# A change to a kernel

A Trainium2 kernel in raw Bass. Each change is traced through the code before it is run; then its result is given, and at the end why.

## The inputs

From the reference program:

~~~python
kernel_name = 'mk_adj_ffn_d1_adj_r2_d765d9'
_drawn_inputs = setup_inputs
def setup_inputs(seed: int=0):
    np.random.seed(seed)
    _w = jnp.asarray
    def _rec_inputs():
        import jax
        import jax.numpy as jnp
        _gk = jax.random.key(seed)
        x = -0.0002928 + 1 * jax.random.normal(jax.random.fold_in(_gk, 1), (4096, 256), jnp.float32)
        _w = (1.0 + jnp.arange(4096, dtype=jnp.float32)) ** (-0.5)
        _w = _w / _w.mean()
        _pij = jnp.clip(0.00195312 * _w[:, None] * _w[None, :], 0.0, 1.0)
        _a = jax.random.uniform(jax.random.fold_in(_gk, 2), (4096, 4096)) < _pij
        _a = jnp.logical_or(_a, jnp.swapaxes(_a, -1, -2))
        _af = _a.astype(jnp.float32)
        adj = _af
        return (x, adj)
    x, adj = _rec_inputs()
    def _L0_gnn_setup():
        import jax, jax.numpy as jnp
        import numpy as np
        AVG_DEG = 32
        key = jax.random.key(seed)
        k1, k2, k3 = jax.random.split(key, 3)
        N, D_IN, D_OUT = (4096, 256, 256)
        x = jax.random.normal(k1, (N, D_IN), dtype=jnp.float32)
        u = jax.random.uniform(k2, (N, N), dtype=jnp.float32)
        A = (u < AVG_DEG / (2.0 * N)).astype(jnp.float32)
        A = A + A.T
        A = jnp.clip(A, 0.0, 1.0) * (1.0 - jnp.eye(N, dtype=jnp.float32))
        W = jax.random.normal(k3, (D_OUT, D_IN), dtype=jnp.float32) * (1.0 / np.sqrt(D_IN))
        b = jnp.zeros((D_OUT,), dtype=jnp.float32)
        return {'x': x, 'A': A, 'W': W, 'b': b}
    _L0_gnn_all = _L0_gnn_setup()
    _L0_gnn_in = {k: v for k, v in _L0_gnn_all.items() if k in ('W', 'b')}
    del _L0_gnn_all
    def _L0_ffn_setup():
        import jax, jax.numpy as jnp
        import numpy as np
        B, S, H, E, K = (8, 2048, 256, 8, 2)
        key = jax.random.key(seed)
        ks = jax.random.split(key, 7)
        s_h = 1.0 / np.sqrt(H)
        s_2h = 1.0 / np.sqrt(2 * H)
        return {'x': jax.random.normal(ks[0], (B, S, H), dtype=jnp.float32), 'gate_w': jax.random.uniform(ks[1], (H, E), minval=-s_h, maxval=s_h, dtype=jnp.float32), 'gate_b': jax.random.uniform(ks[2], (E,), minval=-s_h, maxval=s_h, dtype=jnp.float32), 'w1': jax.random.uniform(ks[3], (E, H, 2 * H), minval=-s_h, maxval=s_h, dtype=jnp.float32), 'b1': jax.random.uniform(ks[4], (E, 2 * H), minval=-s_h, maxval=s_h, dtype=jnp.float32), 'w2': jax.random.uniform(ks[5], (E, 2 * H, H), minval=-s_2h, maxval=s_2h, dtype=jnp.float32), 'b2': jax.random.uniform(ks[6], (E, H), minval=-s_2h, maxval=s_2h, dtype=jnp.float32)}
    _L0_ffn_all = _L0_ffn_setup()
    _L0_ffn_in = {k: v for k, v in _L0_ffn_all.items() if k in ('gate_w', 'gate_b', 'w1', 'b1', 'w2', 'b2')}
    del _L0_ffn_all
    return {'x': x, 'adj': adj, 'L0_gnn_W': _L0_gnn_in['W'], 'L0_gnn_b': _L0_gnn_in['b'], 'L0_ffn_gate_w': _L0_ffn_in['gate_w'], 'L0_ffn_gate_b': _L0_ffn_in['gate_b'], 'L0_ffn_w1': _L0_ffn_in['w1'], 'L0_ffn_b1': _L0_ffn_in['b1'], 'L0_ffn_w2': _L0_ffn_in['w2'], 'L0_ffn_b2': _L0_ffn_in['b2']}
def setup_inputs(seed=0):
    import zlib
    import numpy as np
    out = dict(_drawn_inputs(seed))
    spreads = {'L0_gnn_b': (0.0, 0.1)}
    factors = {'L0_ffn_b1': 5.489, 'L0_ffn_b2': 3.118}
    for name, (base, spread) in spreads.items():
        noise = np.random.default_rng([zlib.crc32(name.encode()), seed]).standard_normal(out[name].shape)
        drawn = base * np.exp(spread * noise) if base else spread * noise
        out[name] = jnp.asarray(drawn.astype(out[name].dtype))
    for name, factor in factors.items():
        out[name] = (out[name] * factor).astype(out[name].dtype)
    return out
~~~

## The kernel

This version passes the check below. Parts that the changes do not touch are left out, as marked.

~~~python
from contextlib import ExitStack
import concourse.bass as bass
from concourse import mybir
N, D = 4096, 256
E, F = 8, 512
P = 128
SB = 512
NSB = N // SB
NT = N // P
TPS = SB // P
KD = D // P
KF = F // P
# ... lines 13 to 16 left out
STAGES = 7
F_STAGES = 4
PSUM_GROUPS = 3
XS_SCALE = 128.0
# ... lines 21 to 26 stand in the diff
W = D + 2
C_IOTA_E = P
C_IOTA_T = C_IOTA_E + E
C_BEFORE = C_IOTA_T + MT
C_TOKEN = C_BEFORE + E * E
NCONST = C_TOKEN + NT + 2
UNROLL = 8
TURNS = (MT - 3) // UNROLL
# ... lines 35 to 45 left out
def timeline():
# ... lines 47 to 54 left out
    timed += [(count_time, 3, ("count", 0)), (arrive[-1] + 8.0, 3, ("down", 0)), (arrive[-1] + 16.0, 3, ("down", 1))]
    now, piece, counted = 0.0, 0, False
    scaled = [0.0] * NSB
    for b in range(NSB):
        for g, (step, i, half, c0, c1) in enumerate(groups):
            if step != b:
                continue
            while piece < PIECES and (piece < PPS * (b + 1) or arrive[piece] <= now):
                now = max(now, arrive[piece]) + 0.3
                tensor.append(("piece", piece))
                piece += 1
                if piece % PPS == 0:
                    timed.append((now, 1, ("prep", piece // PPS - 1)))
                    scaled[piece // PPS - 1] = now + 4.5
            if piece == PIECES and now > count_time and not counted:
                counted = True
                tensor.append(("count", 0))
                timed.append((now + 1.0, 3, ("flag", 0)))
            tensor.append(("group", g))
            now = max(now, scaled[b]) + 1.75 * (c1 - c0)
            timed.append((now, 2, ("group", g)))
    last = [g for g, k in enumerate(groups) if k[0] == NSB - 1]
    tensor = [event for event in tensor if event not in [("group", g) for g in last]]
    timed = [event for _, _, event in sorted(timed) if event not in [("group", g) for g in last]]
    return groups, tensor, timed
def ending():
    order = []
# ... lines 82 to 91 stand in the diff
    ALU = mybir.AluOpType
    ACT = mybir.ActivationFunctionType
    AXX = mybir.AxisListType.X
    groups, tensor_order, vector_order = timeline()
# ... lines 96 to 100 left out
    with ctx:
        def sb(name, shape, dt):
            return ctx.enter_context(nc.sbuf_tensor(name, shape, dt))
        def sem(name):
            return ctx.enter_context(nc.semaphore(name))
        feats = sb("feats", [P, NSB, TPS * D], f32)
        xs = sb("xs", [P, NT, 2, D], f16)
        pool_words = sb("pool_words", [P, nslots * SB + NT * W - NT * D], f32)
# ... lines 109 to 115 left out
        inexact = sb("inexact", [P, 1], i32)
# ... lines 117 to 129 left out
        wT = sb("wT", [P, KD, D], f32)
        bias_rows = sb("bias_rows", [P, D], f32)
# ... lines 132 to 134 left out
        blank = sb("blank", [P, 2, W], f32)
        con = sb("con", [P, NCONST], f32)
        earlier = sb("earlier", [P, P], bf16)
        all_ones = sb("all_ones", [P, P], bf16)
# ... lines 139 to 144 stand in the diff
        ends = sb("ends", [P, E], f32)
        over = scratch[:, :].bitcast(bf16)[:, 0:MT * E].rearrange("p (t e) -> p t e", e=E)
        owner = sb("owner", [P, MT], f32)
        slot_f = sb("slot_f", [P, TOP, NT], f32)
        top_gap = sb("top_gap", [P, NT], f32)
        exp_gap = sb("exp_gap", [P, NT], f32)
        denom = sb("denom", [P, NT], f32)
        slot_of = sb("slot_of", [P, TOP, NT], u32)
        pair_w = sb("pair_w", [P, TOP, NT], f32)
        tile_e = sb("tile_e", [P, -(-MT // 8) * 8], i32)
# ... lines 155 to 158 left out
        rows_out = pool_words[:, 32 * SB:32 * SB + NT * W].rearrange("p (t w) -> p t w", w=W)
# ... lines 160 to 162 left out
        top8 = stage[:, 0, NT * E:2 * NT * E].rearrange("p (t e) -> p t e", e=E)
        idx8 = stage[:, 0, 2 * NT * E:3 * NT * E].bitcast(u32).rearrange("p (t e) -> p t e", e=E)
        rank = stage[:, 0, 3 * NT * E:4 * NT * E].rearrange("p (t e) -> p t e", e=E)
        mask = stage[:, 1, 0:TOP * NT * E].rearrange("p (r t e) -> p r t e", r=TOP, e=E)
        picked = stage[:, 1, TOP * NT * E:(TOP + 1) * NT * E].rearrange("p (t e) -> p t e", e=E)
        x_again = [stage[:, 2 + n, :].rearrange("p (t d) -> p t d", d=D) for n in range(2)]
# ... lines 169 to 171 left out
        b2_rows = feats_words[:, 0:E * D].rearrange("p (e d) -> p e d", e=E)
        y_sb = feats_words[:, E * D:E * D + 4 * D].rearrange("p (r s d) -> p r s d", r=2, s=2)
        sorted_in = feats_words[:, E * D + 4 * D:E * D + 4 * D + RING * 2 * W].rearrange("p (r s w) -> p r s w", r=RING, s=2)
        xT_parts = xs_words[:, 0:2 * KD * ROWS].bitcast(f16).rearrange("p (r s k n) -> p r s k n", r=2, s=2, k=KD)
        h_sb = xs_words[:, 1024:1024 + 2 * KF * ROWS].rearrange("p (r k n) -> p r k n", r=2, k=KF)
        h_parts = xs_words[:, 3072:3072 + 2 * KF * ROWS].bitcast(f16).rearrange("p (r s k n) -> p r s k n", r=2, s=2, k=KF)
# ... lines 178 to 181 left out
        banks = [ctx.enter_context(nc.psum_tensor(f"bank{n}", [P, 512], f32)) for n in range(6)]
# ... lines 183 to 220 left out
        rows_zeroed = sem("rows_zeroed")
# ... lines 222 to 235 left out
        turned_out = sem("turned_out")
        gate_done = sem("gate_done")
        logits_read = sem("logits_read")
        masks_ready = sem("masks_ready")
# ... lines 240 to 245 stand in the diff
        consts_cast = sem("consts_cast")
        scattered_first = [sem(f"scattered_first{n}") for n in range(NSB)]
        meta_ready = sem("meta_ready")
        second_weights = sem("second_weights")
# ... lines 250 to 267 left out
        feats_rows = feats[:, :, :].rearrange("p b (t d) -> p (b t) d", d=D)
# ... lines 269 to 272 left out
        def wait_evacuated(eng, g):
            if g in firsts:
                eng.wait_ge(first_stored, firsts.index(g) + 1)
            else:
                eng.wait_ge(rest_added, rests.index(g) + 1)
# ... lines 278 to 334 left out
        def f_scale(dve):
            links = [0]
            def link(ins):
                links[0] += 1
                ins.then_inc(f_chain, 1)
                dve.wait_ge(f_chain, links[0])
# ... lines 341 to 346 left out
            with dve.Fori(0, NSB) as b:
                dve.wait_ge(f_piece_used, b * PPS + (F_STAGES + PPS))
                nc.vector.tensor_scalar(deg[:, bass.ds(b * TPS, TPS)], degree[0][:, 0:TPS], 1.0, None,
                                        ALU.add).then_inc(f_deg_read, 1)
# ... lines 351 to 358 left out
            nc.vector.tensor_scalar(v, mv[:, :, 1], EPS, None, ALU.add).then_inc(f_pow_safe, 1)
# ... lines 360 to 418 left out
        def _(sp):
# ... lines 420 to 438 left out
            for k in range(NSB):
                sp.wait_ge(scattered_first[k], 16 * TPS)
# ... lines 441 to 455 left out
        def _(pool):
# ... lines 457 to 462 left out
            nc.gpsimd.affine_select(out=ident[:, :], in_=ident[:, :], compare_op=ALU.not_equal, fill=1.0,
                                    base=0, pattern=[[-1, P]], channel_multiplier=1).then_inc(ident_made, 1)
            pool.wait_ge(ident_made, 5)
            for kind, n in vector_order:
                if kind == "piece" and diag_pieces(n + 1) > diag_pieces(n):
                    adj_arrived(pool, n)
                    first = n % PPS * PIECE_TILES % TPS * P
                    for t in range(PIECE_TILES):
                        part = stage[:, n % STAGES, t * SB + first + t * P:t * SB + first + (t + 1) * P]
                        last = nc.gpsimd.tensor_tensor(part, part, ident[:, :], ALU.add)
                    last.then_inc(diag_added, 1)
                if kind == "piece" and on_pool(n):
# ... lines 475 to 478 left out
                    nc.gpsimd.tensor_tensor(unequal[:, done % 2, :], stage[:, n % STAGES, :], a8_piece(n),
                                            ALU.subtract).then_inc(piece_compared, 1)
                if kind == "prep":
# ... lines 482 to 484 left out
                if kind == "down" and n == 0:
# ... lines 486 to 490 left out
            with pool.If(is_inexact(pool)):
                f_power(pool)
            def power(n, width):
# ... lines 494 to 511 stand in the diff
                        out=out[:, :],
                        out_offset=bass.IndirectOffsetOnAxis(ap=sorted_in[:, slot, s, D + 1:D + 2].bitcast(u32), axis=0),
                        in_=y_sb[:, parity, s, :], in_offset=None, compute_op=ALU.add).then_inc(added, 16)
# ... lines 515 to 524 left out
            for tile in range(TURNS * UNROLL + 1, MT):
# ... lines 526 to 529 left out
            pool.wait_ge(added, 32 * MT)
        @block.scalar
        def _(act):
            def sum_difference(n):
                done = sum(on_pool(k) for k in range(n))
                act.wait_ge(piece_compared, done + 1)
                part = unequal[:, done % 2, :]
                nc.scalar.activation(part, part, ACT.Abs, accum_out=mism[:, n:n + 1]).then_inc(difference_summed, 1)
            def load_x_again(k):
                act.dma_start(x_again[k % 2], x_tiles[:, ORDER[k] * TPS:(ORDER[k] + 1) * TPS, :]).then_inc(x_again_in[k % 2], 16)
            def store_first(g):
                _, i, half, _, _ = groups[g]
                act.wait_ge(group_done, g + 1)
                nc.scalar.activation(feats_cols[:, i, half, :], banks[g % PSUM_GROUPS][:, :],
# ... lines 544 to 570 left out
            act.dma_start(x_sorted.rearrange("(n p s) w -> p n (s w)", p=P, s=2),
                          blank[:, :, :].rearrange("p s w -> p (s w)").unsqueeze(1).to_broadcast([P, MT, 2 * W])
                          ).then_inc(rows_zeroed, 16)
            act.dma_start(out[N:N + ROWS, :].rearrange("(s p) d -> p s d", p=P), blank[:, :, 0:D]).then_inc(out_sent, 16)
# ... lines 575 to 582 left out
            for kind, k in ending():
                if kind == "groups":
# ... lines 585 to 587 left out
                elif kind == "z":
# ... lines 589 to 593 left out
                elif kind == "t":
                    act.wait_ge(turned, k + 1)
                    if k:
                        act.wait_ge(gate_done, k)
                    for half in range(KD):
# ... lines 599 to 606 stand in the diff
                                     ACT.Copy, scale=W_SCALE).then_inc(w2_high, 1)
            def xT_high_part(n, parity):
                act.wait_ge(tile_turned, n + 1)
                act.wait_ge(h_summed, n - 1 + AHEAD)
                nc.scalar.activation(xT_parts[:, parity, 0].rearrange("p k n -> p (k n)"), degree[parity][:, :],
                                     ACT.Copy).then_inc(xT_high, 1)
            def relu(n, parity, e):
                act.wait_ge(h_summed, n + 1 + AHEAD)
                act.wait_ge(h_low, n - 1 + AHEAD)
                for f in range(KF):
                    last = nc.scalar.activation(
                        h_sb[:, parity, f, :], banks[2 * parity + f // 2][:, f % 2 * ROWS:(f % 2 + 1) * ROWS], ACT.Relu,
                        bias=b1_cols[:, bass.ds(e, 1), f:f + 1].rearrange("p a b -> p (a b)"), scale=1.0 / W_SCALE)
                last.then_inc(h_relu, 1)
            def weight_rows(n, parity, slot):
                act.wait_ge(y_ready, n + 1 + AHEAD)
                for s in range(2):
                    last = nc.scalar.activation(y_sb[:, parity, s, :], y_sb[:, parity, s, :], ACT.Copy,
                                                scale=sorted_in[:, slot, s, D:D + 1])
# ... lines 626 to 637 left out
            for n in range(TURNS * UNROLL, MT):
                if n + 2 < MT:
# ... lines 640 to 644 left out
        def _(dve):
            links = [0]
            def link(ins):
                links[0] += 1
                ins.then_inc(chain, 1)
                dve.wait_ge(chain, links[0])
# ... lines 651 to 655 left out
            def add_group(n):
# ... lines 657 to 662 left out
                if rests.index(n):
                    dve.wait_ge(rest_added, rests.index(n))
                nc.vector.tensor_tensor(feats_cols[:, i, half, :], feats_cols[:, i, half, :],
                                        banks[n % PSUM_GROUPS][:, :], ALU.add).then_inc(rest_added, 1)
            def linear_and_norm(k):
# ... lines 668 to 670 left out
                tiles = [feats_rows[:, i * TPS + j, :] for j in range(TPS)]
                for j in range(TPS):
                    last = nc.vector.scalar_tensor_tensor(
                        out=tiles[j], in0=degree[j // 2][:, j % 2 * D:(j % 2 + 1) * D],
                        scalar=dis_down[:, i * TPS + j:i * TPS + j + 1], in1=bias_rows[:, :], op0=ALU.mult, op1=ALU.add)
                link(last)
                for j in range(TPS):
                    last = nc.vector.scalar_tensor_tensor(out=tiles[j], in0=tiles[j], scalar=0.0, in1=x_again[k % 2][:, j, :],
                                                          op0=ALU.max, op1=ALU.add)
                last.then_inc(z_used, 1)
                dve.wait_ge(z_used, k + 1)
                for j in range(TPS):
                    last = nc.vector.bn_stats(stats_z[:, j, :], tiles[j])
                link(last)
                for j in range(TPS):
                    last = nc.vector.bn_aggr(mv_z[:, j, :], stats_z[:, j, :])
                link(last)
                v, t, u, y = (newton_z[:, n, 0:TPS] for n in range(4))
                nc.vector.tensor_scalar(v, mv_z[:, :, 1], EPS, None, ALU.add).then_inc(norm_safe, 1)
# ... lines 690 to 694 left out
                for j in range(TPS):
                    last = nc.vector.tensor_scalar(normed(k)[:, j, :], tiles[j], mv_z[:, j, 0:1], newton_z[:, 3, j:j + 1],
                                                   ALU.subtract, ALU.mult)
                last.then_inc(normed_ready, 1)
            def top_two(k):
                dve.wait_ge(gate_done, k + 1)
                rows = slice(k * TPS, (k + 1) * TPS)
                nc.vector.tensor_tensor(logits[:, rows, :], banks[3][:, 0:TPS * E].rearrange("p (t e) -> p t e", e=E),
                                        gate_bias[:, :].unsqueeze(1).to_broadcast([P, TPS, E]),
                                        ALU.add).then_inc(logits_read, 1)
                dve.wait_ge(logits_read, k + 1)
                for t in range(rows.start, rows.stop):
                    last = nc.vector.max(top8[:, t, :], logits[:, t, :])
                link(last)
# ... lines 709 to 751 stand in the diff
                    if n:
                        dve.wait_ge(xs_ready, n)
                    for k in range(TPS):
                        last = nc.vector.bn_stats(stats[:, k, :], feats_rows[:, n * TPS + k, :])
                    link(last)
                    for k in range(TPS):
                        last = nc.vector.bn_aggr(mv[:, n * TPS + k, :], stats[:, k, :])
                    link(last)
                    cols = slice(n * TPS, (n + 1) * TPS)
                    link(nc.vector.tensor_scalar(var[:, cols], mv[:, cols, 1], EPS, XS_SCALE ** -2, ALU.add, ALU.mult))
                elif kind == "piece":
# ... lines 763 to 767 left out
                    nc.vector.scalar_tensor_tensor(
                        out=scratch[:, :].bitcast(mybir.dt.uint8), in0=stage[:, n % STAGES, :], scalar=1.0, in1=a8_piece(n),
                        op0=ALU.mult, op1=ALU.not_equal, accum_out=mism[:, n:n + 1]).then_inc(piece_checked, 1)
                elif kind == "prep":
                    dve.wait_ge(deg_summed, PPS * (n + 1))
                    cols = slice(n * TPS, (n + 1) * TPS)
                    v, y = newton[:, 0, :], newton[:, 3, :]
                    nc.vector.tensor_copy(deg[:, cols], degree[n % 2][:, 0:TPS]).then_inc(deg_read, 1)
                    dve.wait_ge(deg_read, n + 1)
                    nc.vector.scalar_tensor_tensor(out=v, in0=deg[:, cols], scalar=DEG_FLOOR, in1=var[:, cols],
                                                   op0=ALU.max, op1=ALU.mult).then_inc(deg_safe, 1)
# ... lines 779 to 781 left out
                    link(nc.vector.scalar_tensor_tensor(out=rscale[:, cols], in0=deg[:, cols], scalar=0.0, in1=y,
                                                        op0=ALU.is_gt, op1=ALU.mult))
# ... lines 784 to 786 left out
                    link(last)
                    rows = feats_rows[:, cols, :]
                    link(nc.vector.tensor_copy(xs[:, cols, 0, :], rows))
                    nc.vector.tensor_tensor(xs[:, cols, 1, :], rows, xs[:, cols, 0, :],
                                            ALU.subtract).then_inc(xs_ready, 1)
                elif kind == "count":
                    dve.wait_ge(piece_checked, sum(not on_pool(m) for m in range(PIECES)))
                    dve.wait_ge(difference_summed, sum(on_pool(m) for m in range(PIECES)))
                    link(nc.vector.tensor_scalar(mism[:, :], mism[:, :], 0.0, None, ALU.not_equal))
                    nc.vector.tensor_reduce(found[:, :], mism[:, :], AXX, ALU.add).then_inc(found_ready, 1)
                elif kind == "flag":
                    dve.wait_ge(found_summed, 1)
                    nc.vector.tensor_copy(inexact[0:1, :], banks[5][0:1, 0:1]).then_inc(inexact_ready, 1)
                elif kind == "down" and n == 0:
                    nc.vector.tensor_scalar(newton_z[:, 0, :], deg[:, :], DEG_FLOOR, XS_SCALE ** 2, ALU.max,
                                            ALU.mult).then_inc(down_safe, 1)
                elif kind == "down":
# ... lines 804 to 806 left out
                    nc.vector.scalar_tensor_tensor(out=dis_down[:, :], in0=deg[:, :], scalar=0.0, in1=newton_z[:, 3, :],
                                                   op0=ALU.is_gt, op1=ALU.mult).then_inc(down_ready, 1)
                    dve.wait_ge(down_ready, 1)
                elif kind == "group" and n in rests:
# ... lines 811 to 814 left out
            nc.vector.tensor_copy(earlier[:, :], con[:, 0:P]).then_inc(consts_cast, 1)
            nc.vector.memset(all_ones[:, :], 1.0).then_inc(consts_cast, 1)
            dve.wait_ge(zeros_made, 1)
            nc.vector.tensor_copy(blank[:, :, D + 1].bitcast(i32), con[:, C_TOKEN + NT:C_TOKEN + NT + 2]).then_inc(consts_cast, 1)
            for e in range(E):
                dve.wait_ge(w1_high, e + 1)
# ... lines 821 to 826 stand in the diff
            for kind, k in ending():
                if kind == "groups":
                    for g in last_groups[k]:
                        if g in rests:
                            add_group(g)
                elif kind == "z":
                    linear_and_norm(k)
# ... lines 834 to 850 stand in the diff
                                        xT_parts[:, parity, 0].rearrange("p k n -> p (k n)"),
                                        ALU.subtract).then_inc(xT_low, 1)
            def split_hidden(n, parity):
                dve.wait_ge(h_relu, n + 1)
# ... lines 855 to 857 left out
                nc.vector.tensor_tensor(h_parts[:, parity, 1], h_sb[:, parity], h_parts[:, parity, 0],
                                        ALU.subtract).then_inc(h_low, 1)
            def expert_out(n, parity, e):
                dve.wait_ge(y_summed, n + 1 + AHEAD)
                dve.wait_ge(landed, n + LANDED)
                for s in range(2):
                    last = nc.vector.scalar_tensor_tensor(
                        out=y_sb[:, parity, s, :], in0=banks[4 + parity][:, s * D:(s + 1) * D], scalar=1.0 / W_SCALE,
                        in1=b2_rows[:, bass.ds(e, 1), :].rearrange("p a d -> p (a d)"), op0=ALU.mult, op1=ALU.add)
# ... lines 867 to 880 left out
            for n in range(TURNS * UNROLL, MT):
                if n + 2 < MT:
                    xT_low_part(n + 2, n % 2)
                if n + 1 < MT:
# ... lines 885 to 887 left out
        def _(pe):
            def product_group(n):
# ... lines 890 to 893 left out
                tiles = range(c0 * TPS, c1 * TPS)
# ... lines 895 to 902 left out
            for kind, n in tensor_order:
                if kind == "piece":
# ... lines 905 to 908 left out
                    for k in range(PIECE_TILES):
                        for i in range(TPS):
                            last = nc.tensor.matmul(
                                degree[b % 2][:, i:i + 1], a8_piece(n)[:, k * SB + i * P:k * SB + (i + 1) * P], ones8[:, :],
                                start=(p == 0 and k == 0 and i == 0), stop=(p == PPS - 1 and k == PIECE_TILES - 1),
                                skip_group_check=True)
# ... lines 915 to 925 left out
            for kind, k in ending():
                if kind == "groups":
                    for g in last_groups[k]:
                        product_group(g)
                elif kind == "z":
# ... lines 931 to 937 left out
                    for j in range(TPS):
                        for half in range(KD):
                            last = nc.tensor.matmul(degree[j // 2][:, j % 2 * D:(j % 2 + 1) * D],
# ... lines 941 to 943 left out
                elif kind == "t":
# ... lines 945 to 947 left out
                    for half in range(KD):
                        for j in range(TPS):
                            last = nc.tensor.transpose(banks[4 + half][:, j * P:(j + 1) * P],
                                                       normed(k)[:, j, half * P:(half + 1) * P], ident[:, :])
                    last.then_inc(turned, 1)
                elif kind == "g":
# ... lines 954 to 976 stand in the diff
                for half in range(KD):
                    for s in range(2):
                        last = nc.tensor.transpose(degree[parity][:, half * ROWS + s * P:half * ROWS + (s + 1) * P],
                                                   sorted_in[:, slot, s, half * P:(half + 1) * P], ident[:, :])
                last.then_inc(tile_turned, 1)
            def hidden(n, parity, e):
                pe.wait_ge(xT_low, n + 1)
                for f in range(KF):
                    for half in range(KD):
                        for x_part, w_part in ((0, 0), (1, 0), (0, 1)):
                            last = nc.tensor.matmul(
                                banks[2 * parity + f // 2][:, f % 2 * ROWS:(f % 2 + 1) * ROWS],
# ... lines 989 to 992 left out
            def down(n, parity, e):
                pe.wait_ge(h_low, n + 1 + AHEAD)
                pe.wait_ge(y_ready, n - 1 + AHEAD)
                for s in range(2):
                    for f in range(KF):
                        for h_part, w_part in ((0, 0), (0, 1), (1, 0)):
                            last = nc.tensor.matmul(
                                banks[4 + parity][:, s * D:(s + 1) * D], h_parts[:, parity, h_part, f, s * P:(s + 1) * P],
                                w2s[:, bass.ds(e, 1), w_part, f, :].rearrange("p a n -> p (a n)"),
# ... lines 1002 to 1008 stand in the diff
            turn_rows(1, 1, 16, 1)
            hidden(0, 0, expert_of(pe, 0))
            with pe.Fori(0, TURNS) as turn:
                es = experts_of(pe, turn * UNROLL, UNROLL + 1, "pe")
# ... lines 1013 to 1017 left out
            for n in range(TURNS * UNROLL, MT):
                if n + 2 < MT:
                    turn_rows(n + 2, (n + 2) % RING, 16 * ((n + 2) // RING + 1), n % 2)
                if n + 1 < MT:
                    hidden(n + 1, (n + 1) % 2, expert_of(pe, n + 1))
                down(n, n % 2, expert_of(pe, n))
def kernel(x, adj, L0_gnn_W, L0_gnn_b, L0_ffn_gate_w, L0_ffn_gate_b, L0_ffn_w1, L0_ffn_b1, L0_ffn_w2, L0_ffn_b2):
# ... lines 1025 to 1028 left out
    arrays = {
        "x": np.ascontiguousarray(x), "adj_pieces": pieces.reshape(PIECES, P, PIECE),
        "gnn_wT": np.ascontiguousarray(np.asarray(L0_gnn_W).T), "gnn_b": np.ascontiguousarray(L0_gnn_b).reshape(1, D),
        "gate_w": np.ascontiguousarray(L0_ffn_gate_w), "gate_b": np.ascontiguousarray(L0_ffn_gate_b).reshape(1, E),
        "w1": np.ascontiguousarray(L0_ffn_w1), "b1": np.ascontiguousarray(np.asarray(L0_ffn_b1).reshape(E, KF, P).transpose(2, 0, 1)),
        "w2": np.ascontiguousarray(L0_ffn_w2), "b2": np.ascontiguousarray(L0_ffn_b2).reshape(E * D),
    }
    con = np.zeros((P, NCONST), np.float32)
    con[:, 0:P] = np.triu(np.ones((P, P)), 1)
    con[:, C_IOTA_E:C_IOTA_E + E] = np.arange(E)
    con[:, C_IOTA_T:C_IOTA_T + MT] = np.arange(MT)
    con[:, C_BEFORE:C_BEFORE + E * E] = ROWS * np.tril(np.ones((E, E)), -1).reshape(-1)
    tiles = [i * TPS + j for i in ORDER for j in range(TPS)] + [NT, NT + 1]
# ... lines 1042 to 1044 left out
    ins = [nc.dram_tensor(name, a.shape, mybir.dt.from_np(a.dtype), kind="ExternalInput").ap()
# ... lines 1046 to 1050 left out
~~~

## The check

Each version is built for the chip and then run in the instruction-level simulator with its race detector on. The run must end, and the outputs must be finite and agree with the reference within bounds. A version can fail by a data race, a semaphore race, a deadlock, NaN or inf, wrong values, a read of memory that it has not written, or a refusal by the build. The simulator fills memory that was never written with NaN and refuses most reads of bytes that still belong to an earlier tile.

## Change 1, to the kernel above

~~~diff
--- before.py
+++ after.py
@@ -21,6 +21,7 @@
 W_SCALE = 64.0
 EPS = 1e-5
 ORDER = [NSB - 1] + list(range(NSB - 1))
+PART_ENDS = (4, 8)
 TOP = 2
 ROWS = 2 * P
 MT = N * TOP // ROWS + E - 1
@@ -82,10 +83,14 @@
     for k in range(NSB + 3):
         if k < NSB:
             order.append(("groups", k))
-        for kind, lag in (("z", 1), ("t", 2), ("g", 3)):
-            if 0 <= k - lag < NSB:
+        for kind, lag in (("z", 1), ("route", 3), ("t", 2), ("g", 3)):
+            if kind == "route" and k - lag in PART_ENDS:
+                order.append((kind, PART_ENDS.index(k - lag)))
+            elif kind != "route" and 0 <= k - lag < NSB:
                 order.append((kind, k - lag))
-    return order + [("route", 0)]
+    return order + [("route", len(PART_ENDS) - 1)]
+def tiles_of(part):
+    return range(PART_ENDS[part - 1] * TPS if part else 0, PART_ENDS[part] * TPS)
 def build(nc, x, adj_pieces, gnn_wT, gnn_b, gate_w, gate_b, w1, b1, w2, b2, consts, out):
     f32, f16, f8, bf16 = mybir.dt.float32, mybir.dt.float16, mybir.dt.float8e4, mybir.dt.bfloat16
     i32, u32 = mybir.dt.int32, mybir.dt.uint32
@@ -139,6 +144,14 @@
         mask_sum = sb("mask_sum", [P, NT, E], bf16)
         idxf = sb("idxf", [P, TOP, NT], f32)
         counts_i = sb("counts_i", [P, 2, E], i32)
+        total = sb("total", [P, E], f32)
+        room = sb("room", [P, E], f32)
+        offset = sb("offset", [P, E], f32)
+        rows_used = sb("rows_used", [P, 1], f32)
+        ended = sb("ended", [P, MT], f32)
+        ended_i = sb("ended_i", [P, MT], i32)
+        shift = sb("shift", [P, E], f32)
+        grown = sb("grown", [P, E], f32)
         tiles_f = sb("tiles_f", [P, E], f32)
         prod8 = sb("prod8", [P, E, E], f32)
         base = sb("base", [P, E], f32)
@@ -240,6 +253,7 @@
         ranked = sem("ranked")
         rank_read = sem("rank_read")
         slots_ready = sem("slots_ready")
+        tiles_known = sem("tiles_known")
         gap_ready = sem("gap_ready")
         exp_ready = sem("exp_ready")
         pair_w_ready = sem("pair_w_ready")
@@ -494,18 +508,31 @@
                 pool.wait_ge(norm_safe, n + 1)
                 nc.gpsimd.tensor_tensor(newton_z[:, 3, 0:width], newton_z[:, 0, 0:width], minus_half[:, 0:width],
                                         ALU.pow).then_inc(norm_pow, 1)
-            for k in range(NSB):
-                power(k, TPS)
-            pool.wait_ge(rows_zeroed, 16)
-            pool.wait_ge(slots_ready, 1)
-            pool.wait_ge(meta_ready, 2)
-            for r in range(TOP):
-                for t in range(NT):
+            def scatter(part, r, tiles):
+                if r == 0 and tiles[0] == tiles_of(part)[0]:
+                    pool.wait_ge(rows_zeroed, 16)
+                    pool.wait_ge(slots_ready, part + 1)
+                    pool.wait_ge(meta_ready, 2 * part + 2)
+                for t in tiles:
                     if r and t % TPS == 0:
+                        pool.wait_ge(scattered_first[t // TPS], 16 * TPS)
+                        nc.gpsimd.tensor_copy(rows_out[:, t:t + TPS, D], pair_w[:, 1, t:t + TPS]).then_inc(second_weights, 1)
                         pool.wait_ge(second_weights, t // TPS + 1)
                     nc.gpsimd.indirect_dma_start(
                         out=x_sorted[:, :], out_offset=bass.IndirectOffsetOnAxis(ap=slot_of[:, r, t:t + 1], axis=0),
                         in_=rows_out[:, t, :], in_offset=None).then_inc(scattered if r else scattered_first[t // TPS], 16)
+            powered = 0
+            for part in range(len(PART_ENDS)):
+                while powered < min(NSB, PART_ENDS[part] + 3):
+                    power(powered, TPS)
+                    powered += 1
+                for r in range(TOP):
+                    tiles = tiles_of(part)
+                    for start in range(tiles.start, tiles.stop, 2 * TPS):
+                        scatter(part, r, tiles[start - tiles.start:start - tiles.start + 2 * TPS])
+                        if powered < NSB:
+                            power(powered, TPS)
+                            powered += 1
             def add_rows(parity, slot):
                 for s in range(2):
                     nc.gpsimd.indirect_dma_start(
@@ -599,8 +626,9 @@
                         last = nc.scalar.activation(xT_gate[:, half, :], banks[4 + half][:, :], ACT.Copy)
                     last.then_inc(turned_out, 1)
                 elif kind == "route":
+                    cols = slice(tiles_of(k).start, tiles_of(k).stop)
                     act.wait_ge(gap_ready, k + 1)
-                    nc.scalar.activation(exp_gap[:, :], top_gap[:, :], ACT.Exp).then_inc(exp_ready, 1)
+                    nc.scalar.activation(exp_gap[:, cols], top_gap[:, cols], ACT.Exp).then_inc(exp_ready, 1)
             act.wait_ge(w2_in, 16 * E)
             for e in range(E):
                 nc.scalar.activation(w2s[:, e, 0].rearrange("p k d -> p (k d)"), w2_in_sb[:, e * KF * D:(e + 1) * KF * D],
@@ -709,43 +737,70 @@
                 for t in range(rows.start, rows.stop):
                     last = nc.vector.max_index(idx8[:, t, :], top8[:, t, :], logits[:, t, :])
                 link(last)
-            def route():
-                nc.vector.tensor_tensor(top_gap[:, :], top8[:, :, 1], top8[:, :, 0], ALU.subtract).then_inc(gap_ready, 1)
+            def route(part):
+                tiles = tiles_of(part)
+                count = len(tiles)
+                cols = slice(tiles.start, tiles.stop)
+                def spread(a):
+                    return a.unsqueeze(1).to_broadcast([P, count, E])
+                nc.vector.tensor_tensor(top_gap[:, cols], top8[:, cols, 1], top8[:, cols, 0],
+                                        ALU.subtract).then_inc(gap_ready, 1)
+                link(nc.vector.tensor_copy(idxf[:, :, cols], idx8[:, cols, 0:TOP].rearrange("p t r -> p r t")))
                 for r in range(TOP):
-                    link(nc.vector.tensor_copy(idxf[:, r, :], idx8[:, :, r]))
-                    link(nc.vector.tensor_tensor(mask[:, r], iota_e.unsqueeze(1).to_broadcast([P, NT, E]),
-                                                 idxf[:, r, :].unsqueeze(2).to_broadcast([P, NT, E]), ALU.is_equal))
-                nc.vector.tensor_tensor(mask_sum[:, :, :], mask[:, 0], mask[:, 1], ALU.add).then_inc(masks_ready, 1)
-                dve.wait_ge(exp_ready, 1)
-                link(nc.vector.tensor_scalar(denom[:, :], exp_gap[:, :], 1.0, None, ALU.add))
-                link(nc.vector.reciprocal(pair_w[:, 0, :], denom[:, :]))
-                nc.vector.tensor_tensor(pair_w[:, 1, :], exp_gap[:, :], pair_w[:, 0, :], ALU.mult).then_inc(pair_w_ready, 1)
-                nc.vector.tensor_copy(rows_out[:, :, D], pair_w[:, 0, :]).then_inc(meta_ready, 1)
-                nc.vector.tensor_copy(rows_out[:, :, D + 1].bitcast(i32), con[:, C_TOKEN:C_TOKEN + NT]).then_inc(meta_ready, 1)
-                dve.wait_ge(ranked, 1)
-                link(nc.vector.tensor_copy(rank[:, :, :], banks[3][:, 0:NT * E].rearrange("p (t e) -> p t e", e=E)))
-                nc.vector.tensor_scalar(counts_i[:, 0, :], banks[3][:, NT * E:(NT + 1) * E], float(ROWS - 1), None,
+                    last = nc.vector.tensor_tensor(mask[:, r, cols], spread(iota_e),
+                                                   idxf[:, r, cols].unsqueeze(2).to_broadcast([P, count, E]), ALU.is_equal)
+                link(last)
+                nc.vector.tensor_tensor(mask_sum[:, cols, :], mask[:, 0, cols], mask[:, 1, cols], ALU.add).then_inc(masks_ready, 1)
+                dve.wait_ge(exp_ready, part + 1)
+                link(nc.vector.tensor_scalar(denom[:, cols], exp_gap[:, cols], 1.0, None, ALU.add))
+                link(nc.vector.reciprocal(pair_w[:, 0, cols], denom[:, cols]))
+                nc.vector.tensor_tensor(pair_w[:, 1, cols], exp_gap[:, cols], pair_w[:, 0, cols], ALU.mult).then_inc(pair_w_ready, 1)
+                nc.vector.tensor_copy(rows_out[:, cols, D], pair_w[:, 0, cols]).then_inc(meta_ready, 1)
+                nc.vector.tensor_copy(rows_out[:, cols, D + 1].bitcast(i32),
+                                      con[:, C_TOKEN + cols.start:C_TOKEN + cols.stop]).then_inc(meta_ready, 1)
+                dve.wait_ge(ranked, part + 1)
+                nc.vector.tensor_tensor(rank[:, 0:count], banks[3][:, 0:count * E].rearrange("p (t e) -> p t e", e=E),
+                                        spread(total[:, :]), ALU.add).then_inc(rank_read, 1)
+                dve.wait_ge(rank_read, 2 * part + 1)
+                nc.vector.tensor_tensor(total[:, :], banks[3][:, count * E:(count + 1) * E], total[:, :],
                                         ALU.add).then_inc(rank_read, 1)
-                dve.wait_ge(rank_read, 1)
+                dve.wait_ge(rank_read, 2 * part + 2)
+                link(nc.vector.scalar_tensor_tensor(out=counts_i[:, 0, :], in0=total[:, :], scalar=float(ROWS - 1),
+                                                    in1=room[:, :], op0=ALU.add, op1=ALU.subtract))
                 link(nc.vector.tensor_scalar(counts_i[:, 1, :], counts_i[:, 0, :], ROWS.bit_length() - 1, None,
                                              ALU.logical_shift_right))
                 link(nc.vector.tensor_copy(tiles_f[:, :], counts_i[:, 1, :]))
                 link(nc.vector.tensor_tensor(prod8[:, :, :], before, tiles_f[:, :].unsqueeze(1).to_broadcast([P, E, E]),
                                              ALU.mult))
                 link(nc.vector.tensor_reduce(base[:, :], prod8[:, :, :], AXX, ALU.add))
+                link(nc.vector.tensor_scalar(base[:, :], base[:, :], rows_used[:, :], None, ALU.add))
                 link(nc.vector.scalar_tensor_tensor(out=ends[:, :], in0=base[:, :], scalar=1.0 / ROWS, in1=tiles_f[:, :],
                                                     op0=ALU.mult, op1=ALU.add))
-                link(nc.vector.tensor_tensor(rank[:, :, :], rank[:, :, :],
-                                             base[:, :].unsqueeze(1).to_broadcast([P, NT, E]), ALU.add))
+                link(nc.vector.tensor_tensor(shift[:, :], base[:, :], room[:, :], ALU.subtract))
+                link(nc.vector.tensor_tensor(shift[:, :], shift[:, :], offset[:, :], ALU.subtract))
+                link(nc.vector.tensor_tensor(picked[:, 0:count], rank[:, 0:count], spread(room[:, :]), ALU.is_ge))
+                link(nc.vector.tensor_tensor(picked[:, 0:count], picked[:, 0:count], spread(shift[:, :]), ALU.mult))
+                link(nc.vector.tensor_tensor(rank[:, 0:count], rank[:, 0:count], spread(offset[:, :]), ALU.add))
+                link(nc.vector.tensor_tensor(rank[:, 0:count], rank[:, 0:count], picked[:, 0:count], ALU.add))
                 for r in range(TOP):
-                    link(nc.vector.tensor_tensor(picked[:, :, :], mask[:, r], rank[:, :, :], ALU.mult))
-                    link(nc.vector.tensor_reduce(slot_f[:, r, :], picked[:, :, :], AXX, ALU.add))
+                    link(nc.vector.tensor_tensor(picked[:, 0:count], mask[:, r, cols], rank[:, 0:count], ALU.mult))
+                    link(nc.vector.tensor_reduce(slot_f[:, r, cols], picked[:, 0:count], AXX, ALU.add))
+                nc.vector.tensor_copy(slot_of[:, :, cols], slot_f[:, :, cols]).then_inc(slots_ready, 1)
                 link(nc.vector.tensor_tensor(over[:, :, :], iota_t.unsqueeze(2).to_broadcast([P, MT, E]),
                                              ends[:, :].unsqueeze(1).to_broadcast([P, MT, E]), ALU.is_ge))
                 link(nc.vector.tensor_reduce(owner[:, :], over[:, :, :], AXX, ALU.add))
-                link(nc.vector.tensor_scalar(tile_e[:, 0:MT], owner[:, :], float(E - 1), None, ALU.min))
-                nc.vector.tensor_copy(slot_of[:, :, :], slot_f[:, :, :]).then_inc(slots_ready, 1)
-                dve.wait_ge(pair_w_ready, 1)
+                link(nc.vector.tensor_tensor(ended[:, :], ended[:, :], owner[:, :], ALU.add))
+                if part == len(PART_ENDS) - 1:
+                    link(nc.vector.tensor_copy(ended_i[:, :], ended[:, :]))
+                    nc.vector.tensor_scalar(tile_e[:, 0:MT], ended_i[:, :], E - 1, None, ALU.bitwise_and).then_inc(tiles_known, 1)
+                    dve.wait_ge(tiles_known, 1)
+                else:
+                    link(nc.vector.tensor_scalar(grown[:, :], tiles_f[:, :], 0.0, None, ALU.is_gt))
+                    link(nc.vector.tensor_tensor(grown[:, :], grown[:, :], shift[:, :], ALU.mult))
+                    link(nc.vector.tensor_tensor(offset[:, :], offset[:, :], grown[:, :], ALU.add))
+                    link(nc.vector.scalar_tensor_tensor(out=room[:, :], in0=tiles_f[:, :], scalar=float(ROWS), in1=room[:, :],
+                                                        op0=ALU.mult, op1=ALU.add))
+                    link(nc.vector.tensor_scalar(rows_used[:, :], ends[:, E - 1:E], float(ROWS), None, ALU.mult))
             dve.wait_ge(x_in, 16)
             for kind, n in vector_order:
                 if kind == "norm":
@@ -821,6 +876,11 @@
                 nc.vector.scalar_tensor_tensor(out=w1s[:, e, 1], in0=w1_in_sb[:, e % 2, :].rearrange("p (k n) -> p k n", k=KD),
                                                scalar=W_SCALE, in1=w1s[:, e, 0], op0=ALU.mult,
                                                op1=ALU.subtract).then_inc(w1_low, 1)
+            link(nc.vector.memset(total[:, :], 0.0))
+            link(nc.vector.memset(room[:, :], 0.0))
+            link(nc.vector.memset(offset[:, :], 0.0))
+            link(nc.vector.memset(rows_used[:, :], 0.0))
+            link(nc.vector.memset(ended[:, :], 0.0))
             iota_e = con[:, C_IOTA_E:C_IOTA_E + E]
             iota_t = con[:, C_IOTA_T:C_IOTA_T + MT]
             before = con[:, C_BEFORE:C_BEFORE + E * E].rearrange("p (a b) -> p a b", a=E)
@@ -834,17 +894,13 @@
                 elif kind == "g":
                     top_two(k)
                 elif kind == "route":
-                    route()
+                    route(k)
             for e in range(E):
                 dve.wait_ge(w2_high, e + 1)
                 nc.vector.scalar_tensor_tensor(out=w2s[:, e, 1].rearrange("p k d -> p (k d)"),
                                                in0=w2_in_sb[:, e * KF * D:(e + 1) * KF * D], scalar=W_SCALE,
                                                in1=w2s[:, e, 0].rearrange("p k d -> p (k d)"), op0=ALU.mult,
                                                op1=ALU.subtract).then_inc(w2_low, 1)
-            for k in range(NSB):
-                dve.wait_ge(scattered_first[k], 16 * TPS)
-                rows = slice(k * TPS, (k + 1) * TPS)
-                nc.vector.tensor_copy(rows_out[:, rows, D], pair_w[:, 1, rows]).then_inc(second_weights, 1)
             def xT_low_part(n, parity):
                 dve.wait_ge(xT_high, n + 1)
                 nc.vector.tensor_tensor(xT_parts[:, parity, 1].rearrange("p k n -> p (k n)"), degree[parity][:, :],
@@ -954,23 +1010,27 @@
                     pe.wait_ge(turned_out, k + 1)
                     if k:
                         pe.wait_ge(logits_read, k)
+                    if k in PART_ENDS:
+                        pe.wait_ge(rank_read, 2 * PART_ENDS.index(k) + 2)
                     for j in range(TPS):
                         for half in range(KD):
                             last = nc.tensor.matmul(banks[3][:, j * E:(j + 1) * E], xT_gate[:, half, j * P:(j + 1) * P],
                                                     gate[:, half, :], start=half == 0, stop=half == KD - 1)
                     last.then_inc(gate_done, 1)
                 else:
-                    pe.wait_ge(masks_ready, 1)
-                    pe.wait_ge(logits_read, NSB)
-                    flat = mask_sum[:, :, :].rearrange("p t e -> p (t e)")
-                    nc.tensor.matmul(banks[3][:, 0:NT * E], earlier[:, :], flat, start=True, stop=False,
+                    tiles = tiles_of(k)
+                    count = len(tiles)
+                    pe.wait_ge(masks_ready, k + 1)
+                    pe.wait_ge(logits_read, PART_ENDS[k])
+                    flat = mask_sum[:, tiles.start:tiles.stop, :].rearrange("p t e -> p (t e)")
+                    nc.tensor.matmul(banks[3][:, 0:count * E], earlier[:, :], flat, start=True, stop=False,
                                      skip_group_check=True)
-                    for t in range(1, NT):
-                        nc.tensor.matmul(banks[3][:, t * E:NT * E], all_ones[:, :], flat[:, 0:(NT - t) * E],
-                                         start=False, stop=t == NT - 1, skip_group_check=True)
-                    for t in range(NT):
-                        last = nc.tensor.matmul(banks[3][:, NT * E:(NT + 1) * E], all_ones[:, :], mask_sum[:, t, :],
-                                                start=False, stop=t == NT - 1, skip_group_check=True)
+                    for t in range(1, count):
+                        nc.tensor.matmul(banks[3][:, t * E:count * E], all_ones[:, :], flat[:, 0:(count - t) * E],
+                                         start=False, stop=t == count - 1, skip_group_check=True)
+                    for t in tiles:
+                        last = nc.tensor.matmul(banks[3][:, count * E:(count + 1) * E], all_ones[:, :], mask_sum[:, t, :],
+                                                start=False, stop=t == tiles[-1], skip_group_check=True)
                     last.then_inc(ranked, 1)
             def turn_rows(n, slot, loads, parity):
                 pe.wait_ge(sorted_load[slot], loads)
@@ -1002,7 +1062,7 @@
                                 start=(f == 0 and h_part == w_part), stop=(f == KF - 1 and h_part == 1))
                 last.then_inc(y_summed, 1)
             pe.wait_ge(w2_low, E)
-            pe.wait_ge(slots_ready, 1)
+            pe.wait_ge(tiles_known, 1)
             pe.sem_inc(h_summed, AHEAD)
             pe.sem_inc(y_summed, AHEAD)
             turn_rows(0, 0, 16, 0)
~~~

### Trace

1. Hunks in order.
   - Constants: adds `PART_ENDS = (4, 8)`.
   - `ending()`: adds a "route" event at lag 3 and makes the final one `len(PART_ENDS) - 1`; adds `tiles_of`.
   - Buffers: eight small SBUF tensors (`total`, `room`, `offset`, `rows_used`, `ended`, `ended_i`, `shift`, `grown`).
   - Semaphore: adds `tiles_known`.
   - Pool: `power` calls interleaved with scatters; the second-weight copy moves here from DVE.
   - ACT: exp by part.
   - DVE: `route(part)` with running totals; five memsets; the old `second_weights` loop goes.
   - PE: the gate waits on `rank_read`; rank matmuls in bank 3 by part; the final wait becomes `tiles_known`.

2. Event order. With `NSB` = 8, k runs 0 to 10. `k - lag in PART_ENDS` holds at k = 7 (7-3 = 4), giving route 0. The value 8 needs k = 11, outside the loop, so the appended event is route 1. At k = 7 the order is groups 7, z 6, route 0, t 5, g 4. g 3 came at k = 6, so blocks 0 to 3 have logits. Parts are tiles 0..15 and 16..31.

3. Can the engines block each other at k = 7? DVE route 0 follows z 6, raises `gap_ready` 1 and `masks_ready` 1, then waits `exp_ready` 1 and `ranked` 1. ACT reaches route 0 before t 5, so its `gate_done` 5 wait does not stand in front. PE reaches route 0 after z 6, waits `masks_ready` 1 and `logits_read` 4 (top_two(3) gave 4), and raises `ranked` 1. PE t 5 follows, then g 4 waits `rank_read` 2, raised in DVE route 0. ACT t 5 then gets `gate_done` 5 from g 4. No cycle in the printed waits. The interior of ACT's and PE's z is left out.

4. Does Pool starve DVE? Before part 0, `min(NSB, 4 + 3)` = 7, so powers 0..6 run. z 6 needs only power 6. Then `scatter(0, 0, tiles 0..7)` waits `slots_ready` 1 and `meta_ready` 2, both from route 0, which precedes z 7 on DVE. Power 7 follows this scatter and waits `norm_safe` 8 from z 7. z 7 needs no scatter. Part 1 has nothing left to power and waits `slots_ready` 2 and `meta_ready` 4.

5. Slices: `tiles[start - tiles.start : ... + 2 * TPS]` gives 0..7, 8..15, then 16..23, 24..31. The first-chunk test is true once per part, at r = 0.

6. Second weights. For r = 1, t = 0: Pool waits `scattered_first[0]` 64, four DMAs of 16, so the full increment of every read of those rows has arrived. It copies `pair_w[:, 1, 0:4]` into column D, increments `second_weights` and waits 1. Across parts t//4+1 runs 1..8 without a jump. The explicit wait also covers DMA reads from partitions served by other Q7 cores.

7. Who orders `pair_w[:, 1]` before Pool's read, since no printed line now waits for `pair_w_ready`? DVE writes it, then issues the two `meta_ready` copies. The VectorE queue is strict FIFO, and the Trainium skill's PSUM page says engine-attached updates fire on completion. The kernel's repeated `last.then_inc` idiom rests on the same in-queue completion, although that page does not spell out completion order between two DVE instructions. The later `slots_ready` comes after many self-waits as well, `rank_read` and `link` included, so Pool is well behind the write.

8. Bank 3. Route 0 writes columns 0..127 with `start=True`, then 128..135 with `start=False`. The first matmul cleared the whole bank's bits, so the count columns overwrite on first touch and add afterwards. The triangular loop reaches t = 15 with `flat[:, 0:8]`. The old gate columns were read before `logits_read` 4. g 4's next start waits `rank_read` 2, after both DVE reads. Part 1 waits `logits_read` 8. The later hidden(1), which uses bank 3, is behind `tiles_known`.

9. Part 0 numbers. `total`, `room`, `offset` and `rows_used` are zeroed and linked beforehand. Suppose expert 0 has 300 rows: `counts_i` = 555, shifted by 8 gives 2 tiles, base 0. Every rank is at least room 0, so slot = rank + base. Then `offset` = base - 0, `room` = 512, and `rows_used` = 256 times the last end. An expert with zero rows keeps room 0 and offset 0.

10. Part 1 numbers. Suppose `total` becomes 600: 600+255-512 = 343, one tile. Rank 300 lies below room 512 and takes slot 300+offset, inside its old second tile. Rank 512 takes 512+offset+(base-512-offset) = base, the first new row. If no growth is needed (total 500), 243>>8 = 0 and no rank reaches room. The numerator never turns negative, because room exceeds the old total by at most 255. Final tiles per expert are ceil(total/256), so at most 39 = MT.

11. Tile owners. Let U be the tiles used by part 0. For t < U the first pass gives e and the second gives 0, since all part-1 ends are at least U. For t >= U the first gives 8, the second gives e. `& 7` recovers e. Unused tiles hold 16, which becomes 0: a legal expert, with blank zero-weight rows. `ended_i` is int32 and the AND has an integer immediate, as the neighbouring shift does. Legal raw-bit work on DVE.

12. DVE hazards. `rank` is written, `rank_read` waited, then `total` updated and waited. `base`, `ends`, `shift`, `picked` and `rank` are each linked before reuse. The two masks share one link on the later one. Each PSUM operation has one PSUM input. `mask` fills words 0..511 and `picked` 512..767 of `stage[:, 1]`; x copies lie in slots 2 and 3.

13. Do early metadata writes hit adjacency bytes still in use? Columns D and D+1 of tiles 0..15 end at word 4127 of `rows_out`, just ahead of tile 16 at 4128. If `normed(k)` is that view, z 4 already wrote there; its definition is left out. Part 1 writes disjoint columns of `slot_of`, `pair_w` and `rows_out` while Pool's DMAs read part 0.

14. Moved readiness of `tile_e`. DVE waits `tiles_known` itself; PE waits it before `expert_of`. ACT's `xT_high_part` waits `tile_turned`, raised by PE after that wait. The exact place of ACT's expert reads is left out, as are SP's load waits; the printed SP line waits all `scattered_first` at 64.

15. Space grows by roughly half a KiB per partition; the total cannot be formed, as `nslots` is unseen.

16. Weighing. No printed line yields a failure. The riskiest new access is Pool's read of `pair_w[:, 1]` and its write of column D; `pool.wait_ge(meta_ready, 2 * part + 2)`, the `slots_ready` wait and the `scattered_first` wait close it. Residual risk lies in unseen waits that may still use `slots_ready` 1. The forecast is a pass.

Verdict before the run: it passes the check (chance of passing: 79 in 100).

### Result

The version passed the check.

## Why change 1 passed

A near version deadlocked:

~~~text
DeadlockException: Deadlock detected!
simulate(): machine quiescent with 20 timeline(s) still parked — deadlock:
  core 0 I-1144: parked on SemWait { wait: SyncWait { sync_type: semaphore, id: 170, ant_name: Some("slots_ready"), wait_mode: sem_ge_imm, wait_value: Some(1), wait_reg: None }, receive_overhead_ns: 8 }
  core 0 I-2058: parked on SemWait { wait: SyncWait { sync_type: semaphore, id: 165, ant_name: Some("gate_done"), wait_mode: sem_ge_imm, wait_value: Some(5), wait_reg: None }, receive_overhead_ns: 8 }
[cut]
~~~

From that version to this one:

~~~diff
--- before.py
+++ after.py
@@ -84,11 +84,9 @@
         if k < NSB:
             order.append(("groups", k))
-        for kind, lag in (("z", 1), ("t", 2)):
-            if 0 <= k - lag < NSB:
+        for kind, lag in (("z", 1), ("route", 3), ("t", 2), ("g", 3)):
+            if kind == "route" and k - lag in PART_ENDS:
+                order.append((kind, PART_ENDS.index(k - lag)))
+            elif kind != "route" and 0 <= k - lag < NSB:
                 order.append((kind, k - lag))
-        if k - 3 in PART_ENDS:
-            order.append(("route", PART_ENDS.index(k - 3)))
-        if 0 <= k - 3 < NSB:
-            order.append(("g", k - 3))
     return order + [("route", len(PART_ENDS) - 1)]
 def tiles_of(part):
@@ -526,5 +524,5 @@
             powered = 0
             for part in range(len(PART_ENDS)):
-                while powered < min(NSB, PART_ENDS[part] + 2):
+                while powered < min(NSB, PART_ENDS[part] + 3):
                     power(powered, TPS)
                     powered += 1
~~~

The easiest place to break is the round k = 7, where route 0 needs ACT, PE and Pool to be free. The code decides it: a queue must not stand at a wait whose increment lies behind its own later work.

On ACT, the order `("z", 1), ("route", 3), ("t", 2), ("g", 3)` puts the exp before t 5. In the near version t 5 came first and waited `gate_done` 5. That needs g 4, which waits `rank_read` 2; DVE raises it only after `exp_ready` 1, behind t 5 on ACT. The parked `gate_done` 5 fits this.

On Pool, `PART_ENDS[part] + 3` issues powers 0 to 6 before `slots_ready` 1 is awaited. With `+ 2` only 0 to 5 were issued. DVE must finish z 6 before route 0, and z 6 needs power 6, so Pool likely parked on `slots_ready` 1, as the message shows. The wait inside z for the power is left out.

The Pool cycle alone can explain both parked waits, since it stops DVE before route 0 and so g 4 never comes. The ACT cycle follows from the printed waits, but neither edit was run alone. The message is cut and names no engines.

On a chip. No chip run of this version is shown, and a pass in the simulator leaves that open.

The trace in hindsight. The forecast was right. Steps 3 and 4 decided it: the first finds ACT's route 0 before t 5 and its `gate_done` 5 wait, the second counts `min(NSB, 4 + 3)` = 7 powers, so z 6 is served before Pool waits `slots_ready` 1.



Step 16 calls Pool's `pair_w[:, 1]` read the riskiest access, while the near run broke on the queue orders of steps 3 and 4. Step 13 rested on the left-out `normed(k)`, step 14 on left-out ACT and SP lines, step 15 on an unseen total, and step 3 left the interior of z open. The pass settles these for the build and the simulator run.

To carry over. When a late phase is split and moved into a pipelined event order, write out each engine's queue for the round where the early part lands, and check that every wait ahead of its contribution is met by work that does not need it. Count helper operations issued before a blocking wait against the last one the producer needs first.
